# A change to a kernel

A Trainium2 kernel in raw Bass. Each change is traced through the code before it is run; then its result is given, and at the end why.

## The inputs

From the reference program:

~~~python
kernel_name = 'mk_gnn_resnorm_d4_gnn_r8_66adf8'
~~~

The reference program's inputs, by name, type and shape:

~~~text
x: float32 [6250, 64]
src: int32 [206250]
dst: int32 [206250]
edge_attr_16: float32 [206250, 16]
edge_attr_64: float32 [206250, 64]
edge_weight: float32 [206250]
L0_gnn_emb_ea: float32 [16, 64]
L0_gnn_Wl0: float32 [64, 64]
L0_gnn_bl0: float32 [64]
L0_gnn_Wr0: float32 [64, 64]
L0_gnn_Wl1: float32 [64, 64]
L0_gnn_bl1: float32 [64]
L0_gnn_Wr1: float32 [64, 64]
L0_gnn_Wl2: float32 [64, 64]
L0_gnn_bl2: float32 [64]
L0_gnn_Wr2: float32 [64, 64]
L1_gnn_W1_0: float32 [64, 64]
L1_gnn_W2_0: float32 [64, 64]
L1_gnn_W1_1: float32 [64, 64]
L1_gnn_W2_1: float32 [64, 64]
L3_gnn_W1: float32 [64, 64]
L3_gnn_as1: float32 [8, 8]
L3_gnn_ad1: float32 [8, 8]
L3_gnn_b1: float32 [64]
L3_gnn_W2: float32 [64, 64]
L3_gnn_as2: float32 [8, 8]
L3_gnn_ad2: float32 [8, 8]
L3_gnn_b2: float32 [64]
L3_gnn_W3: float32 [64, 64]
L3_gnn_as3: float32 [8, 8]
L3_gnn_ad3: float32 [8, 8]
L3_gnn_b3: float32 [64]
~~~

## The kernel

This version passes the check below. Parts that the changes do not touch are left out, as marked.

~~~python
import itertools
import numpy as np
import concourse.bass as bass
from concourse import mybir
from concourse.alu_op_type import AluOpType as ALU
from contextlib import ExitStack
F32 = mybir.dt.float32
B16 = mybir.dt.bfloat16
I32 = mybir.dt.int32
ACT = mybir.ActivationFunctionType
AX = mybir.AxisListType.X
N, E, D, EA, H, C = 6250, 206250, 64, 16, 8, 8
P = 128
G = 7
GE = G * P
NG = -(-E // GE)
EP = NG * GE
CH = 512
NCH = -(-(N + 64) // CH)
NP = NCH * CH
TC = CH // P
WIN = 32
SUB = P // H
NSUB = WIN // SUB
R = 3
RR = 6
ROW = D + H
BIG = float(2 ** 50)
EPS = 1e-5
SLOPE = 0.2
PARTS = 3
PART = NG // PARTS
TS = NP // P
GB = 4
SL = 112
MW = 120
NBK = 46
PC = 4
NPC = TS // PC
PW = D + 4
UB = 6
LEAD = 2
GR = 12
QUAD = P // WIN
QUADS = [QUAD, G - QUAD]
# ... lines 46 to 51 stand in the diff
assert TS == PC * NPC and TS == GC * NGC and NG == PARTS * PART and 2 * NG <= 512
assert N * 2521 < 1 << 24 and all(n * 2521 >> 17 == n // TS for n in range(N))
assert NG - GB * NBK == NBK + 1 and 0 <= NG - (GB + SAGE_GROUPS) * SAGE_BLOCKS < GB
assert SAGE_BLOCKS <= NBK
assert NBK % UB and SAGE_BLOCKS % UB and RR == UB and RR % R == 0 and RR * (NG // RR) < NG
def ds(start, size):
    return bass.ds(start, size)
def bc(ap, shape, axis):
    return ap.unsqueeze(axis).broadcast_to(shape)
class Sem:
    def __init__(self, handle):
        self.handle, self.base = handle, 0
    def at(self, count):
        return self.base + count
    def done(self, total):
        self.base += total
def due(count):
    return not isinstance(count, int) or count > 0
class Chain:
    def __init__(self, engine, sem):
        self.engine, self.sem, self.n, self.offset, self.per = engine, sem, 0, 0, 0
    def __call__(self, ins):
        self.n += 1
        ins.then_inc(self.sem.handle, 1)
        self.engine.wait_ge(self.sem.handle, self.sem.at(self.offset + self.n))
    def mark(self, ins):
        self.n += 1
        ins.then_inc(self.sem.handle, 1)
    def join(self):
        self.engine.wait_ge(self.sem.handle, self.sem.at(self.offset + self.n))
    def close(self):
        n, self.n = self.n, 0
        return n
def build(nc, A, out):
    ctx = ExitStack()
    with ctx:
        def sb(name, shape, dt=F32):
            return ctx.enter_context(nc.sbuf_tensor(name, shape, dt))
        def sem(name):
            return Sem(ctx.enter_context(nc.semaphore(name)))
        def dram(name, shape, dt=F32):
            return nc.dram_tensor(name, shape, dt, kind="Internal").ap()
        node_table = dram("node_table", (NP, D))
        gat_table = dram("gat_table", (NP, ROW))
        bins = dram("bins", ((NBK * SL + GB * GE) * TS, PW))
        adj = dram("adj", (NBK, P, TS * MW))
# ... lines 98 to 180 left out
        far_hot, cells, pays = lay(xT[:], [(RR, PC * MW), (RR, PC * PW), (RR, PC * PW)])
        near, turned, adj_out, attr64, attr_first, attr_bin = lay(work[:], [
            (R, PC * SLW // 2), (R, PC * P), (R, PC * MW), (R, G * D), (R, P), (GB, P)])
        near_later, attr_later, parts_later = lay(work[:], [(RR, PC * SLW // 2), (RR, P), (3, TS * D // 2)])
# ... lines 185 to 198 left out
        blocks = lay(work[:], [(NGC, GC * MW)])[0] + lay(xT[:], [(NGC, GC * MW)])[0]
# ... lines 200 to 211 left out
        both = spare_y[:, 0:GT * (TS + GT)].rearrange("p (j n) -> p j n", n=TS + GT)
# ... lines 213 to 230 left out
        scores = ctx.enter_context(nc.psum_tensor("scores", [P, 1024], F32))
        scores2 = ctx.enter_context(nc.psum_tensor("scores2", [P, 1024], F32))
        bank = {i: ctx.enter_context(nc.psum_tensor(f"bank{i}", [P, 512], F32)) for i in [4, 5, 6, 7]}
        bank[0], bank[1], bank[2], bank[3] = scores2[:, 0:512], scores2[:, 512:1024], scores[:, 0:512], scores[:, 512:1024]
# ... lines 235 to 259 left out
        names = ["bad_counted", "bad_summed", "ids_split", "bins_hot", "bins_counted", "meta_ready", "ranked", "slot_ready", "bin_ea_ready", "pay_ready",
                 "spread", "near_ready", "fetched", "joined", "cells_ready", "far_hot_ready", "weighed", "turned_ready", "adj_ready",
                 "adj_out_ready", "cells_summed", "accumulated", "auxsel_ready",
# ... lines 263 to 270 left out
        earlier = work[:, R * GE:R * GE + P]
# ... lines 272 to 281 left out
        with nc.Block() as block:
# ... lines 283 to 300 left out
            def _(ve):
# ... lines 302 to 322 left out
                link.mark(nc.vector.tensor_scalar(blockbase[:], counts[:, 0:NBK], float(SL * TS), None, ALU.mult))
# ... lines 324 to 347 left out
                link(nc.vector.tensor_scalar(clamped, placed, 1.0, float(MW), ALU.max, ALU.min))
# ... lines 349 to 406 left out
        def further(engine, group, window=None, closing=None, whole=0, opening=None):
# ... lines 408 to 439 left out
        def sum_further(name, table, attr, aux):
            n_load = 1 + attr + aux
            width = D + 1 if aux else D
            with nc.Block() as block:
# ... lines 444 to 467 left out
                def _(pe):
# ... lines 469 to 473 left out
                    def window(g, k, start):
# ... lines 475 to 480 left out
                        for j in range(G):
                            last = nc.tensor.matmul(bank[3][0:width, 0:WIN], msg[0][:, j, 0:width], sel[0][:, j, :],
# ... lines 483 to 486 left out
                def _(ve):
                    nc.vector.memset(shift[:], 0.0).then_inc(f_done.handle, 1)
                    def cleared():
                        settle(ve, nc.vector.memset(accT[0:width, :], 0.0))
# ... lines 491 to 505 left out
                    def window(g, k, start):
# ... lines 507 to 510 left out
                        w = accT[0:width, ds(start, WIN)]
                        settle(ve, nc.vector.tensor_tensor(w, w, bank[3][0:width, 0:WIN], ALU.add))
# ... lines 513 to 518 left out
        def gat_further(name):
            with nc.Block() as block:
# ... lines 521 to 571 left out
                def _(ac):
                    def group(g):
                        ac.wait_ge(f_rows.handle, (g + 1) * 16 * G)
                        ac.sem_inc(s_passed.handle, 1)
                        nc.scalar.activation(rep[:].rearrange("p j (a h) -> p j a h", h=H),
                                             bc(rows[0][:, :, D:ROW], [P, G, SUB, H], 2), ACT.Copy
                                             ).then_inc(f_rep.handle, 1)
                    def window(g, k, start):
# ... lines 580 to 588 left out
                        nc.scalar.activation(avm[:], bank[6][0:WIN, 64:64 + 2 * H], ACT.Copy).then_inc(token_scalar_tensor.handle, 1)
# ... lines 590 to 631 left out
                        ve.wait_ge(token_tensor_vector.handle, 1)
                        ve.sem_clear(token_tensor_vector.handle)
                        ed = bank[4][:, 0:G * 2 * H].rearrange("p (j v) -> p j v", v=2 * H)
                        settle(ve, nc.vector.tensor_tensor(z[:], rows[0][:, :, D:ROW], ed[:, :, 0:H], ALU.add))
                        settle(ve, nc.vector.scalar_tensor_tensor(z[:], z[:], SLOPE, z[:], ALU.mult, ALU.max))
                        settle(ve, nc.vector.tensor_tensor(z[:], z[:], ed[:, :, H:2 * H], ALU.subtract))
                        nc.vector.tensor_scalar(z[:], z[:], 0.0, None, ALU.min).then_inc(token_vector_scalar.handle, 1)
                        ve.wait_ge(token_scalar_vector.handle, 1)
                        ve.sem_clear(token_scalar_vector.handle)
                        nc.vector.tensor_tensor(msg[0][:, :, 0:D].rearrange("p j (h c) -> p j h c", c=C),
                                                     rows[0][:, :, 0:D].rearrange("p j (h c) -> p j h c", c=C),
                                                     bc(msg[0][:, :, D:ROW], [P, G, H, C], 3), ALU.mult).then_inc(token_vector_tensor.handle, 1)
                        ve.wait_ge(token_tensor_vector.handle, 1)
                        ve.sem_clear(token_tensor_vector.handle)
                        w = accT[0:ROW, ds(start, WIN)]
                        settle(ve, nc.vector.tensor_tensor(w, w, bank[5][0:ROW, 64:64 + WIN], ALU.mult))
                        settle(ve, nc.vector.tensor_tensor(w, w, bank[5][0:ROW, 0:WIN], ALU.add))
                    def closing(g):
                        nc.vector.memset(base_col[:], 0.0).then_inc(f_done.handle, 1)
                    further(ve, group, window, closing)
        def over_blocks(body, B):
            for b in range(UB):
                body(b, b, 0)
            def rest(fori):
                for b in range(UB, B):
                    body(b, b % UB, b // UB)
            return rest
        def after(b, u, it, n):
            return b + n, (u + n) % UB, it + (u + n) // UB
        def laps(per, u, it, j, ring):
            k = per * u + j
            return k % ring, it * (per * UB // ring) + k // ring
        def wait(engine, *pairs):
            some = [(s, c) for s, c in pairs if due(c)]
            for s, c in some:
                engine.wait_ge(s.handle, s.at(c))
            if any(not isinstance(c, int) for s, c in some):
                engine.sem_inc(s_passed.handle, 1)
        def sage_pass(name, table, nodes, B, per, first_pass=False):
            g0, n1 = GB * B, NG - GB * B
            width = D + 1 if first_pass else D
            attr_ring = attr_first if first_pass else attr_later
            AR = len(attr_ring)
# ... lines 675 to 682 stand in the diff
            assert len(at_plain) == per and 0 < n1 - per * B and (per == 1 or not first_pass) and (n1 - per * B == 1 or not first_pass)
            spares = n1 - per * B
            pieces = NPC * B
            cellf = [c.rearrange("p (k w) -> p k w", w=PW) for c in cells]
# ... lines 687 to 698 stand in the diff
                return (per + 1) * b + j - (max(0, b - B) if isinstance(b, int) else 0)
            def spare_spot(k):
                return (*after(B - 1, (B - 1) % UB, (B - 1) // UB, 1 + k // per), k % per)
            def spot(b, u, it, i, n):
                return (*after(b, u, it, (i + n) // NPC), (i + n) % NPC)
            def binned_ahead(b):
                return first_pass and not (isinstance(b, int) and b + LEAD >= B)
            with nc.Block() as block:
                @block.sync
                def _(sp):
                    def plain_loads(b, u, it, j):
                        n = per * b + j
                        a, lap = laps(per, u, it, j, AR)
                        wait(sp, (q["ea_ready"], n - AR + 1))
                        sp.dma_start(attr_ring[a][0:G * EA, :], A["attr16"][ds(n + g0, 1), :, :].rearrange("o k e -> (o k) e")
                                     ).then_inc(s_attr[a].handle, 16)
                    def source_load(b, u):
                        wait(sp, (q["ids_split"], b - 1))
                        sp.dma_start(ids[u % 2][:], A["src_cols"][:, ds(GT * b, GT)]).then_inc(s_ids[u % 2].handle, 16)
                    def bin_load(b, r):
                        m = GB * b + r
                        wait(sp, (q["bin_ea_ready"], m - GB + 1))
                        sp.dma_start(attr_bin[r][0:G * EA, :], A["attr16"][ds(m, 1), :, :].rearrange("o k e -> (o k) e")
                                     ).then_inc(s_attr_bin[r].handle, 16)
                    def aux_load(b, u, it, j):
                        g = (GB + per) * b + j
                        s, lap = laps(GB + per, u, it, j, R)
                        wait(sp, (q["aux_ready"], g - R + 1))
                        sp.dma_start(attr64[s], A["attr64"][ds(g, 1), :, :].rearrange("o p f -> (o p) f")
                                     ).then_inc(s_attr64[s].handle, 16)
                    def near_load(b, u, it, i):
                        qn = NPC * b + i
                        s, lap = laps(NPC, u, it, i, RR)
                        wait(sp, (q["fetched"], qn - RR + 1))
                        sp.dma_start(near_later[s], near_table[ds(b, 1), :, i * PC * SLW:(i + 1) * PC * SLW].rearrange("o p f -> (o p) f")
                                     ).then_inc(s_row[s].handle, 16)
                    def near_keep(b, u, it, i):
                        qn = NPC * b + i
                        s, lap = laps(NPC, u, it, i, R)
                        wait(sp, (q["near_ready"], qn + 1))
                        sp.dma_start(near_table[ds(b, 1), :, i * PC * SLW:(i + 1) * PC * SLW].rearrange("o p f -> (o p) f"), near[s]
                                     ).then_inc(s_row_kept[s].handle, 16)
                    def body(b, u, it):
                        ahead = after(b, u, it, LEAD)
                        for i in range(NPC):
                            if first_pass:
                                near_keep(b, u, it, i)
                            elif not (isinstance(b, int) and NPC * b + i + RR >= pieces):
# ... lines 747 to 770 left out
                    end = after(B - 1, (B - 1) % UB, (B - 1) // UB, 1)
# ... lines 772 to 780 left out
                def _(po):
# ... lines 782 to 786 left out
                            for j in range(G):
                                nc.gpsimd.indirect_dma_start(bins, bass.IndirectOffsetOnAxis(slots[u % 2][:, r * G + j:r * G + j + 1], 0),
                                                             binf[r][:, j, :], None).then_inc(s_binned[r].handle, 16)
                    def half(u, b):
                        return 16 * (b // 2 + 1) if isinstance(b, int) else 8 * (b - u % 2) + 16
                    def gather(b, u, it, j):
                        n = per * b + j
                        s, lap = laps(per, u, it, j, RR)
                        wait(po, (q["rows_free"], n - RR + 1))
                        for k in range(G):
                            nc.gpsimd.indirect_dma_start(rows[s][:, k, 0:D], None, table,
                                                         bass.IndirectOffsetOnAxis(listed_of(n + g0, k), 0)
                                                         ).then_inc(s_rows[s].handle, 16)
                    def body(b, u, it):
                        for j in range(per):
                            gather(b, u, it, j)
                        if binned_ahead(b):
                            scatter(b + LEAD, u + LEAD)
                    if first_pass:
                        for b in range(LEAD):
                            scatter(b, b)
                    for b in range(B):
                        body(b, b % UB, b // UB)
                    for k in range(spares):
                        gather(*spare_spot(k))
                @block.tensor
                def _(pe):
                    def spread_cells(qn, b, u, it, i):
                        s, lap = laps(NPC, u, it, i, RR)
                        wait(pe, (s_pays[s], 16 * lap + 16), (q["near_ready"], qn - 1))
                        for c in range(PC):
                            last = nc.tensor.matmul(spread[(NPC * u + i) % 2][:, c * SL:(c + 1) * SL], lo16[s][:, c, :].broadcast_to([SL, P]),
                                                    ident16[0:SL, 0:SL], start=True, stop=True)
                        last.then_inc(q["spread"].handle, 1)
                    def fetch(qn, b, u, it, i):
                        k = NPC * u + i
                        s, lap = laps(NPC, u, it, i, RR)
                        found = near[k % R] if first_pass else near_later[s]
                        wait(pe, (q["near_ready"], qn + 1) if first_pass else (s_row[s], 16 * lap + 16), (q["joined"], qn - JR + 1))
                        for c in range(PC):
                            for n, part_of in enumerate(nodes):
                                last = nc.tensor.matmul(joint[k % JR][0:SLW, c * D:(c + 1) * D], found[:, c * SLW:(c + 1) * SLW],
                                                        part_of[:, i * PC + c, :], start=n == 0, stop=n == 2)
# ... lines 830 to 838 stand in the diff
                        qn, k = NPC * b + i, NPC * u + i
                        wait(pe, (q["cells_ready"], qn + 1), (q["far_hot_ready"], qn + 1),
                             *([(q["accumulated"], (per + 1) * (b - SR + 1))] if i == 0 else []))
                        for c in range(PC):
                            last = nc.tensor.matmul(sums[u % SR][0:width, 0:MW], cellf[k % RR][0:SL, c, 0:width],
                                                    far_hot[k % RR][0:SL, c * MW:(c + 1) * MW],
                                                    start=i == 0 and c == 0, stop=i == NPC - 1 and c == PC - 1)
                        last.then_inc(q["cells_summed"].handle, 1)
                    def spot_before(b, u, it, i):
                        return (b, u, i - 1) if i else (*after(b, u, it, -1)[:2], NPC - 1)
                    def plain_ea(b, u, it, j):
                        n = per * b + j
                        a, lap = laps(per, u, it, j, AR)
                        wait(pe, (s_attr[a], 16 * lap + 16), (q["rows_free"], n - len(ea_banks) + 1),
                             *([(q["pay_ready"], GB * (b + LEAD) + 2 if binned_ahead(b) else GB * B)] if first_pass else []))
                        nc.tensor.matmul(ea_banks[n_of(u, j) % len(ea_banks)][:, 0:G * D], attr_ring[a][0:G * EA, :], emb[:], start=True, stop=True
                                         ).then_inc(q["ea_ready"].handle, 1)
                    def n_of(u, j):
                        return per * u + j
                    def plain_sums(b, u, it, j):
                        n = per * b + j
                        s, lap = laps(per, u, it, j, RR)
                        wait(pe, (q["msg_ready"], n + 1), (q["sel_ready"], n + 1),
                             (q["accumulated"], acc_of(b, j) - (1 if j == 0 and not (isinstance(b, int) and b > B) else 0)))
                        for c in range(G):
                            last = nc.tensor.matmul(plain_sum, msg[s % R][:, c, 0:width], sel[s % R][:, c, :],
                                                    start=c == 0, stop=c == G - 1)
                        last.then_inc(q["sum_ready"].handle, 1)
                    def plain_before(b, u, it, j):
                        return (b, u, it, j - 1) if j else (*after(b, u, it, -1), per - 1)
                    def two_before(b, u, it, i):
                        return (b, u, i - 2) if i > 1 else (*after(b, u, it, -1)[:2], NPC + i - 2)
                    def plain_event(b, u, it, j):
                        plain_ea(b, u, it, j)
                        if not (first_pass or isinstance(b, int) and b == 0 and j == 0):
                            plain_sums(*plain_before(b, u, it, j))
                    def bin_event(b, u, r):
                        m = GB * b + r
                        if r == 0:
                            wait(pe, (q["pay_ready"], m), (q["bins_counted"], b + 1))
                            nc.tensor.matmul(rank_sum, earlier16[:], in_bins[:], start=True, stop=True).then_inc(q["ranked"].handle, 1)
                        wait(pe, (s_attr_bin[r], 16 * (b + 1)), (q["pay_ready"], m),
                             *([(q["slot_ready"], b + 1)] if r == 1 else []), *([(q["rows_free"], b - LEAD + 1)] if r == 2 else []))
                        nc.tensor.matmul(bank[0][:, 0:G * D], attr_bin[r][0:G * EA, :], emb[:], start=True, stop=True
                                         ).then_inc(q["bin_ea_ready"].handle, 1)
                    def aux_event(b, u, it, j):
                        g = (GB + per) * b + j
                        s, lap = laps(GB + per, u, it, j, R)
                        wait(pe, (s_attr64[s], 16 * lap + 16), (q["auxsel_ready"], g + 1), (q["auxacc_done"], g))
                        k = (GB + per) * u + j
                        for c in range(G):
                            last = nc.tensor.matmul(aux_sum, attr64[s][:, c * D:(c + 1) * D], aux_sel[k % 2][:, c, :],
                                                    start=c == 0, stop=c == G - 1)
                        last.then_inc(q["aux_ready"].handle, 1)
                    def body(b, u, it):
                        ahead = after(b, u, it, LEAD)
                        for i in range(NPC):
                            qn, k = NPC * b + i, NPC * u + i
                            if first_pass and not (isinstance(b, int) and qn + 2 >= pieces):
                                spread_cells(qn + 2, *spot(b, u, it, i, 2))
                            fetch(qn, b, u, it, i)
                            if first_pass:
                                if i in at_bin and binned_ahead(b):
                                    bin_event(ahead[0], ahead[1], at_bin.index(i))
                                if i in at_aux:
                                    aux_event(b, u, it, at_aux.index(i))
                            if i in at_plain:
                                plain_event(b, u, it, at_plain.index(i))
                            if first_pass and i == at_sums:
                                plain_sums(b, u, it, 0)
# ... lines 909 to 915 stand in the diff
                                        continue
                                    if n and k == flush[n - 1]:
                                        continue
                                    add_cells(*spot_before(b, u, it, k))
                    if first_pass:
                        for b in range(LEAD):
                            for r in range(GB):
                                bin_event(b, b, r)
                        spread_cells(0, 0, 0, 0, 0)
                        spread_cells(1, 0, 0, 0, 1)
                    over_blocks(body, B)(pe.Fori)
# ... lines 927 to 933 stand in the diff
                    if first_pass:
                        aux_event(*end, 0)
                    plain_sums(*spare_spot(spares - 1))
                @block.vector
                def _(ve):
                    link = Chain(ve, s_ve)
                    ready_further(ve)
                    def near_cells(qn, b, u, it, i):
                        k = NPC * u + i
                        s, lap = laps(NPC, u, it, i, R)
                        wait(ve, (q["spread"], qn + 1), (q["fetched"], qn - R + 1), (s_row_kept[s], 16 * lap))
                        nc.vector.tensor_scalar(near[k % R].rearrange("p (c m) -> p c m", m=SLW)[:, :, 0:SL], spread[k % 2][:, 0:PC * SL].rearrange("p (c m) -> p c m", m=SL), part1[:], None, ALU.is_equal).then_inc(q["near_ready"].handle, 1)
                    def far_cells(qn, s, lap):
                        wait(ve, (s_pays[s], 16 * lap + 16), (q["cells_summed"], qn - RR + 1), *([(q["adj_ready"], qn - RR + 1)] if first_pass else []))
                        nc.vector.tensor_tensor(far_hot[s][0:SL, :].rearrange("p (c m) -> p c m", m=MW), bc(counts[0:SL, 1:MW + 1], [SL, PC, MW], 1),
                                                bc(payf[s][0:SL, :, D + 1], [SL, PC, MW], 2), ALU.is_equal).then_inc(q["far_hot_ready"].handle, 1)
                    def join(qn, k, s):
                        wait(ve, (q["fetched"], qn + 1), (q["cells_summed"], qn - RR + 1))
                        nc.vector.tensor_tensor(cellf[s][0:SL, :, 0:D], joint[k % JR][0:SL, 0:PC * D].rearrange("p (c d) -> p c d", d=D),
                                                payf[s][0:SL, :, 0:D], ALU.add).then_inc(q["joined"].handle, 1)
                    def turned_cells(qn, k, s):
                        wait(ve, (q["adj_ready"], qn - R + 1))
                        nc.vector.tensor_tensor(turned[k % R][0:SL, :].rearrange("p (c m) -> p c m", m=P), bc(counts[0:SL, 1:P + 1], [SL, PC, P], 1),
                                                bc(payf[s][0:SL, :, D], [SL, PC, P], 2), ALU.is_equal).then_inc(q["turned_ready"].handle, 1)
                    def add_block(b, u):
                        base = ve.value_load(first_i[0:1, ds(GB * b, 1)], min_val=0, max_val=N)
                        w = accT[0:width, ds(base, MW)]
                        wait(ve, (q["cells_summed"], NPC * (b + 1)), (q["accumulated"], (per + 1) * (b + 1) - 1))
                        nc.vector.tensor_tensor(w, w, sums[u % SR][0:width, 0:MW], ALU.add).then_inc(q["accumulated"].handle, 1)
                    def plain_add(b, u, it, j):
                        n = per * b + j
                        s, lap = laps(per, u, it, j, RR)
                        wait(ve, (q["sum_ready"], n - R + 1))
                        nc.vector.tensor_tensor(sel[s % R][:], bc(iota[:], [P, G, WIN], 1), bc(drel[:, ds(n + g0, 1), :].rearrange("p o j -> p (o j)"), [P, G, WIN], 2),
                                                ALU.is_equal).then_inc(q["sel_ready"].handle, 1)
                        wait(ve, (s_rows[s], 16 * G * (lap + 1)), (q["ea_ready"], n + 1))
                        nc.vector.tensor_tensor(msg[s % R][:, :, 0:D], rows[s][:, :, 0:D],
                                                ea_banks[(per * u + j) % len(ea_banks)][:, 0:G * D].rearrange("p (j d) -> p j d", d=D), ALU.add
                                                ).then_inc(q["rows_free"].handle, 1)
                    def plain_accumulate(b, u, it, j):
                        n = per * b + j
                        s, lap = laps(per, u, it, j, RR)
                        base = ve.value_load(first_i[0:1, ds(n + g0, 1)], min_val=0, max_val=N)
                        w = accT[0:width, ds(base, WIN)]
                        wait(ve, (q["sum_ready"], n + 1), (q["accumulated"], acc_of(b, j)))
                        nc.vector.tensor_tensor(w, w, plain_sum, ALU.add).then_inc(q["accumulated"].handle, 1)
# ... lines 980 to 1021 left out
                    def aux_accumulate(g):
# ... lines 1023 to 1025 left out
                        nc.vector.tensor_tensor(w, w, aux_sum, ALU.add).then_inc(q["auxacc_done"].handle, 1)
                    def body(b, u, it):
                        ahead = after(b, u, it, LEAD)
                        for i in range(NPC):
                            qn, k = NPC * b + i, NPC * u + i
                            s, lap = laps(NPC, u, it, i, RR)
                            if i == add_at and not (isinstance(b, int) and b == 0):
# ... lines 1033 to 1053 left out
                        nc.vector.tensor_tensor(sooner, bc(counts[:, 0:GT], [P, GT, GT], 1), bc(counts[:, 0:GT], [P, GT, GT], 2), ALU.is_lt)
                        for b in range(LEAD):
                            split(b, b)
                            place(b, b)
                    if first_pass:
                        near_cells(0, 0, 0, 0, 0)
                        near_cells(1, 0, 0, 0, 1)
                    over_blocks(body, B)(ve.Fori)
                    end = after(B - 1, (B - 1) % UB, (B - 1) // UB, 1)
                    plain_event(*end, 0)
                    add_block(B - 1, (B - 1) % UB)
                    if first_pass:
                        aux_event(*end, 0)
                        aux_accumulate(NG - 1)
                    for k in range(1, spares):
                        plain_add(*spare_spot(k))
                        plain_accumulate(*spare_spot(k - 1))
                    plain_accumulate(*spare_spot(spares - 1))
                @block.scalar
                def _(ac):
                    def blank(b, u):
                        wait(ac, (s_blank[u % 2], 16 * (b // 2) if isinstance(b, int) else 8 * (b - u % 2)))
                        width8 = TS * PW // 8
                        ac.dma_start(stored[ds(b, 1), :, :].rearrange("o p (c f) -> (o p) c f", c=8),
                                     bc(zeros[0:SL, 0:width8], [SL, 8, width8], 1)).then_inc(s_blank[u % 2].handle, 16)
                    def weigh(qn, k, s):
                        wait(ac, (q["turned_ready"], qn + 1))
                        for c in range(PC):
                            w = turned[k % R][0:SL, c * P:(c + 1) * P]
                            last = nc.scalar.activation(w, w, ACT.Copy, scale=payf[s][0:SL, c, D + 2:D + 3])
                        last.then_inc(q["weighed"].handle, 1)
                    def cells_load(b, u, it, i):
                        qn = NPC * b + i
                        s, lap = laps(NPC, u, it, i, RR)
                        if first_pass and i == 0:
                            wait(ac, *[(s_binned[r], 16 * G * (b + 1)) for r in range(GB)])
                        wait(ac, (q["weighed" if first_pass else "joined"], qn - RR + 1))
                        ac.dma_start(pays[s][0:SL, :], stored[ds(b, 1), :, i * PC * PW:(i + 1) * PC * PW].rearrange("o p f -> (o p) f")
                                     ).then_inc(s_pays[s].handle, 16)
                    def rectify(qn, s):
                        wait(ac, (q["joined"], qn + 1))
                        nc.scalar.activation(cellf[s][0:SL, :, 0:D], cellf[s][0:SL, :, 0:D], ACT.Relu).then_inc(q["cells_ready"].handle, 1)
                    def keep(b, u, it, i):
# ... lines 1097 to 1103 stand in the diff
                        m = GB * b + r
                        wait(ac, (q["bin_ea_ready"], m + 1), (s_binned[r], 16 * G * b), (q["meta_ready"], b + 1))
                        nc.scalar.activation(binf[r][:, :, 0:D], bank[0][:, 0:G * D].rearrange("p (j d) -> p j d", d=D), ACT.Copy)
                        nc.scalar.activation(binf[r][:, :, D:PW], meta[u % 2][:, r * G:(r + 1) * G, :], ACT.Copy).then_inc(q["pay_ready"].handle, 1)
                    def plain_event(b, u, it, j):
                        n = per * b + j
                        s, lap = laps(per, u, it, j, RR)
                        wait(ac, (q["rows_free"], n + 1))
                        nc.scalar.activation(msg[s % R][:, :, 0:D], msg[s % R][:, :, 0:D], ACT.Relu).then_inc(q["msg_ready"].handle, 1)
                    def body(b, u, it):
                        ahead = after(b, u, it, LEAD)
                        if first_pass and not (isinstance(b, int) and b + LEAD + 1 >= B):
                            blank(b + LEAD + 1, u + LEAD + 1)
                        for i in range(NPC):
                            qn, k = NPC * b + i, NPC * u + i
                            s, lap = laps(NPC, u, it, i, RR)
                            if first_pass and i in at_bin and binned_ahead(b):
                                pack(ahead[0], ahead[1], at_bin.index(i))
                            if i - plain_after in at_plain:
                                plain_event(b, u, it, at_plain.index(i - plain_after))
                            rectify(qn, s)
                            if first_pass:
                                weigh(qn, k, s)
                                if i > 1:
                                    keep(b, u, it, i - 2)
                                elif not (isinstance(b, int) and b == 0):
                                    keep(*after(b, u, it, -1), NPC + i - 2)
                            if not (isinstance(b, int) and qn + RR >= pieces):
                                cells_load(*spot(b, u, it, i, RR))
                    if first_pass:
                        for b in range(LEAD + 1):
                            blank(b, b)
                        for b in range(LEAD):
                            for r in range(GB):
                                pack(b, b, r)
                    for i in range(RR):
                        cells_load(0, 0, 0, i)
                    over_blocks(body, B)(ac.Fori)
                    end = after(B - 1, (B - 1) % UB, (B - 1) // UB, 1)
                    if first_pass:
                        keep(*after(*end, -1), NPC - 2)
                        keep(*after(*end, -1), NPC - 1)
# ... lines 1146 to 1157 left out
            for x in (["spread", "near_ready"] if first_pass else []) + ["fetched", "joined", "cells_ready", "far_hot_ready", "cells_summed"]:
# ... lines 1159 to 1169 left out
        def overflow():
            with nc.Block() as block:
                @block.vector
                def _(ve):
                    link = Chain(ve, s_ve)
                    link(nc.vector.tensor_reduce(bad[:, 0:1], maxrank[:], AX, ALU.max))
                    nc.vector.tensor_scalar(bad16[:], bad[:, 0:1], float(SL), None, ALU.is_ge).then_inc(q["bad_counted"].handle, 1)
# ... lines 1177 to 1186 left out
        def gin_pass(name, table, nodes):
# ... lines 1188 to 1190 left out
            plain_sum = bank[7][0:D, 0:WIN]
            with nc.Block() as block:
# ... lines 1193 to 1203 left out
                def _(ac):
                    def load(b, u, it):
                        for i in range(NGC):
                            s, lap = laps(NGC, u, it, i, NBL)
                            wait(ac, (q["cells_summed"], NGC * b + i - NBL + 1))
                            ac.dma_start(blocks[s], adj[ds(b, 1), :, i * GC * MW:(i + 1) * GC * MW].rearrange("o p f -> (o p) f")
# ... lines 1210 to 1212 left out
                def _(pe):
                    def plain_sums(n, s):
                        wait(pe, (q["msg_ready"], n + 1), (q["sel_ready"], n + 1),
                             (q["accumulated"], 2 * n - 1))
                        for c in range(G):
                            last = nc.tensor.matmul(plain_sum, msg[s % R][:, c, 0:D], sel[s % R][:, c, :],
                                                    start=c == 0, stop=c == G - 1)
                        last.then_inc(q["sum_ready"].handle, 1)
                    def body(b, u, it):
                        for i in range(NGC):
                            s, lap = laps(NGC, u, it, i, NBL)
                            wait(pe, (s_block[s], 16 * lap + 16), *([(q["accumulated"], 2 * (b - 1))] if i == 0 else []))
                            for c in range(GC):
                                last = nc.tensor.matmul(sums[u % 2][0:D, 0:MW], nodes[:, i * GC + c, :], blocks[s][:, c * MW:(c + 1) * MW],
# ... lines 1227 to 1234 left out
                def _(ve):
# ... lines 1236 to 1244 left out
                    def accumulate(n, s):
# ... lines 1246 to 1248 left out
                        nc.vector.tensor_tensor(w, w, plain_sum, ALU.add).then_inc(q["accumulated"].handle, 1)
                    def add_block(b, u):
                        base = ve.value_load(first_i[0:1, ds(GB * b, 1)], min_val=0, max_val=N)
                        w = accT[0:D, ds(base, MW)]
                        wait(ve, (q["cells_summed"], NGC * (b + 1)), (q["accumulated"], 2 * b + 1))
                        nc.vector.tensor_tensor(w, w, sums[u % 2][0:D, 0:MW], ALU.add).then_inc(q["accumulated"].handle, 1)
                    def body(b, u, it):
                        plain_add(b, u, it)
                        if not (isinstance(b, int) and b == 0):
                            accumulate(b - 1, (u - 1) % UB)
# ... lines 1259 to 1261 left out
                    accumulate(B - 1, (B - 1) % UB)
                    add_block(B - 1, (B - 1) % UB)
                    accumulate(B, B % UB)
# ... lines 1265 to 1282 left out
        def by_tile(b, width=D):
            return b[:, 0:TC * width].rearrange("p (t d) -> p t d", d=width)
        def to_nodes(b, src, rhs, width):
            for t in range(TC):
                last = nc.tensor.matmul(b[:, t * width:(t + 1) * width], src[:, t * P:(t + 1) * P], rhs,
# ... lines 1288 to 1319 left out
        def sage_dense(i):
            last_one = i == 2
            with nc.Block() as block:
# ... lines 1323 to 1397 left out
                def _(ac):
                    if i == 0:
                        nc.scalar.activation(auxT[0:1, :], accT[D:D + 1, :], ACT.Copy).then_inc(q["kept"].handle, 1)
                        ac.wait_ge(q["kept"].handle, q["kept"].at(1))
                        for c in range(NCH):
                            ac.wait_ge(q["back_ready"].handle, q["back_ready"].at(c + 1))
                            nc.scalar.activation(chunk(accT, HI, c), flat(turns_out[c % 2][HI, :]), ACT.Copy).then_inc(q["kept"].handle, 1)
# ... lines 1405 to 1408 left out
                    def middle(c):
                        ac.wait_ge(q["rest_ready"].handle, q["rest_ready"].at(c + 1))
                        nc.scalar.activation(Y_parts[1][:, c * TC:(c + 1) * TC, :], rests[c % 3], ACT.Copy).then_inc(q["middle_ready"].handle, 1)
                    for c in range(NCH):
                        if last_one:
                            root(ac, c + 1)
                        else:
                            ac.wait_ge(q["tile_ready"].handle, q["tile_ready"].at(c + 1))
                            nc.scalar.activation(Y_parts[0][:, c * TC:(c + 1) * TC, :], Y[:, c * TC:(c + 1) * TC, :], ACT.Copy
# ... lines 1418 to 1493 left out
        def attend_act(ac, c):
            ac.wait_ge(q["scored"].handle, q["scored"].at(c + 1))
            nc.scalar.activation(chunk(xT, slice(0, H), c), flat(score_of[c % 2][D:D + H, :]), ACT.Copy)
            nc.scalar.activation(chunk(auxT, slice(0, H), c), flat(score_of[c % 2][D + 32:D + 32 + H, :]), ACT.Copy
# ... lines 1498 to 1511 left out
        def gin_dense1():
            with nc.Block() as block:
# ... lines 1514 to 1575 left out
                def _(ac):
                    def back(c):
# ... lines 1578 to 1580 left out
                        nc.scalar.activation(xbufs[c % 2], bank[3][LO, :], ACT.Copy).then_inc(q["x_ready"].handle, 1)
# ... lines 1582 to 1705 left out
        def gat_pass(name):
# ... lines 1707 to 1722 left out
            with nc.Block() as block:
# ... lines 1724 to 1796 left out
                def _(ac):
# ... lines 1798 to 1817 left out
                    def repeat(g, s, it):
# ... lines 1819 to 1821 left out
                        nc.scalar.activation(reps[s % 2].rearrange("p j (a h) -> p j a h", h=H),
                                             bc(rows[s][:, :, D:ROW], [P, G, SUB, H], 2), ACT.Copy
# ... lines 1824 to 2022 left out
~~~

## The check

Each version is built for the chip and then run in the instruction-level simulator with its race detector on. The run must end, and the outputs must be finite and agree with the reference within bounds. A version can fail by a data race, a semaphore race, a deadlock, NaN or inf, wrong values, a read of memory that it has not written, or a refusal by the build. The simulator fills memory that was never written with NaN and refuses most reads of bytes that still belong to an earlier tile.

## Change 1, to the kernel above

~~~diff
--- before.py
+++ after.py
@@ -46,6 +46,7 @@
 BLOADS = 16 * (1 + len(QUADS))
 SAGE_BLOCKS, SAGE_GROUPS = 38, 2
 SLW = P
+LAG = 3
 LISTED = NG - GB * SAGE_BLOCKS
 GC = 13
 NGC = TS // GC
@@ -675,8 +676,8 @@
             ea_banks = [bank[0]] if first_pass else [bank[0], bank[1]]
             at_plain = [5] if first_pass else [2, 8]
             at_sums = 8
-            flush = [0, 3, 7, 12] if first_pass else [3, 7, 12]
-            add_at = 2 if first_pass else 4
+            flush = [3, 7, 12]
+            add_at = LAG if first_pass else 4
             plain_after = 0 if first_pass else 1
             at_bin = [1, 4, 7, 10]
             at_aux = [2, 4, 6, 9, 11]
@@ -687,12 +688,12 @@
             payf = [c.rearrange("p (k w) -> p k w", w=PW) for c in pays]
             lo16 = [c.bitcast(B16).rearrange("p (k w) -> p k w", w=2 * PW)[0:SL, :, 2 * D + 1:2 * D + 2] for c in pays]
             binf = [c.rearrange("p (j w) -> p j w", w=PW) for c in pay]
-            spread, adj_sum = [bank[2], bank[1]], bank[4]
-            joint = [bank[3]] if first_pass else [bank[3], bank[4], bank[2]]
+            spread, adj_sums = [bank[2], bank[1]], [bank[4], bank[7]]
+            joint = [bank[3], bank[6]] if first_pass else [bank[3], bank[4], bank[2]]
             sums = [bank[5]] if first_pass else [bank[5], bank[7]]
             JR, SR = len(joint), len(sums)
-            plain_sum = bank[6][0:width, 0:WIN]
-            aux_sum = bank[7][D:P, 0:WIN]
+            plain_sum = bank[3][0:width, 2 * P:2 * P + WIN] if first_pass else bank[6][0:width, 0:WIN]
+            aux_sum = bank[3][D:P, 3 * P:3 * P + WIN]
             rank_sum = bank[0][:, G * D:G * D + TS]
             stored = bins[0:NBK * SL * TS, :].rearrange("(b p t) w -> b p (t w)", p=SL, t=TS)
             def acc_of(b, j):
@@ -830,9 +831,9 @@
                         last.then_inc(q["fetched"].handle, 1)
                     def adjacency(b, u, i):
                         qn, k = NPC * b + i, NPC * u + i
-                        wait(pe, (q["weighed"], qn + 1), (q["far_hot_ready"], qn + 1), (q["adj_out_ready"], qn))
+                        wait(pe, (q["weighed"], qn + 1), (q["far_hot_ready"], qn + 1), (q["adj_out_ready"], qn - 1))
                         for c in range(PC):
-                            last = nc.tensor.matmul(adj_sum[:, c * MW:(c + 1) * MW], turned[k % R][0:SL, c * P:(c + 1) * P],
+                            last = nc.tensor.matmul(adj_sums[k % 2][:, c * MW:(c + 1) * MW], turned[k % R][0:SL, c * P:(c + 1) * P],
                                                     far_hot[k % RR][0:SL, c * MW:(c + 1) * MW], start=True, stop=True)
                         last.then_inc(q["adj_ready"].handle, 1)
                     def add_cells(b, u, i):
@@ -909,7 +910,9 @@
                             begun = isinstance(b, int) and b == 0
                             if first_pass and not (begun and i < 2):
                                 adjacency(*two_before(b, u, it, i))
-                            if i in flush:
+                            if first_pass and not (begun and i < LAG):
+                                add_cells(*((b, u, i - LAG) if i >= LAG else (b - 1, (u - 1) % UB, NPC + i - LAG)))
+                            if not first_pass and i in flush:
                                 n = flush.index(i)
                                 for k in range(flush[n - 1] if n else 0, i + 1):
                                     if n == 0 and k == 0 and begun:
@@ -927,7 +930,8 @@
                     if first_pass:
                         adjacency(B - 1, (B - 1) % UB, NPC - 2)
                         adjacency(B - 1, (B - 1) % UB, NPC - 1)
-                    add_cells(B - 1, (B - 1) % UB, NPC - 1)
+                    for i in range(NPC - (LAG if first_pass else 1), NPC):
+                        add_cells(B - 1, (B - 1) % UB, i)
                     end = after(B - 1, (B - 1) % UB, (B - 1) // UB, 1)
                     for k in range(spares):
                         plain_event(*spare_spot(k))
@@ -1097,7 +1101,7 @@
                         qn = NPC * b + i
                         s, lap = laps(NPC, u, it, i, R)
                         wait(ac, (q["adj_ready"], qn + 1), (s_kept[s], 16 * lap))
-                        nc.scalar.activation(adj_out[s], adj_sum[:, 0:PC * MW], ACT.Copy).then_inc(q["adj_out_ready"].handle, 1)
+                        nc.scalar.activation(adj_out[s], adj_sums[(NPC * u + i) % 2][:, 0:PC * MW], ACT.Copy).then_inc(q["adj_out_ready"].handle, 1)
                         wait(ac, (q["adj_out_ready"], qn + 1))
                         ac.dma_start(adj[ds(b, 1), :, i * PC * MW:(i + 1) * PC * MW].rearrange("o p f -> (o p) f"), adj_out[s]).then_inc(s_kept[s].handle, 16)
                     def pack(b, u, r):
~~~

### Trace

1. The hunks in diff order.
   - `LAG = 3` is new.
   - `flush` becomes `[3, 7, 12]` for both passes, and first-pass `add_at` goes from 2 to 3.
   - First-pass PSUM map: `adj_sums` = banks 4 and 7, and `joint` = banks 3 and 6. `plain_sum` moves to bank 3 columns 256 to 287, and `aux_sum` to bank 3 columns 384 to 415.
   - `adjacency` waits `adj_out_ready` for `qn - 1` and writes `adj_sums[k % 2]`.
   - The first-pass TensorE body calls `add_cells` once per spot, three spots behind.
   - The TensorE tail adds the last three cells instead of one.
   - `keep` reads `adj_sums[(NPC * u + i) % 2]`.

2. Sizes. NG is 231, TS is 52 and NPC is 13. The first pass has per = 1. NG - GB*NBK = 47 = NBK + 1 fits its assert of one spare, so B = 46 and there are 598 pieces.

3. Do the bank 3 columns overlap? `fetch` writes `joint[k % JR][0:SLW, c * D:(c + 1) * D]` for c below 4, which is columns 0 to 255. `plain_sum` has 65 rows at 256 to 287, and `aux_sum` has rows 64 to 127 at 384 to 415. All are disjoint and below 512. The aux output still starts at partition 64, as it did in bank 7.

4. Can a `start=True` of `fetch` damage an open sum in bank 3? The Trainium skill (PSUM page) says `first_mm` clears bits over the whole bank in the written quadrants and leaves the data. Only a group with matmuls still to come would lose. `plain_sums` issues its seven matmuls in one loop, `aux_event` does the same, and each c of `fetch` closes its three before the next c. TensorE matmuls run in program order, so no bank 3 group is open when another starts. The finished sums keep their data.

5. Is the reuse of each joint bank ordered? `fetch(qn)` waits `joined` at qn - JR + 1 = qn - 1, so `join(qn - 2)` has read that bank. The parity of k against qn: k = 13u + i, and six blocks make 78, which is even, so k % 2 follows qn % 2 across laps. qn = 78 gives u = 0, i = 0, k = 0 and bank 3; qn = 77 gives k = 77 and bank 6. `join` uses `joint[k % JR]` with its own k. Ordered.

6. Plain and aux reuse. `plain_sums(b)` waits `accumulated` at 2b - 1. The increments run plain 0, block 0, plain 1, block 1, as the waits 2b in `plain_accumulate` and 2b + 1 in `add_block` force, so plain b - 1 has been read. `aux_event` waits `auxacc_done` for g. The same bytes are never rewritten early.

7. VectorE may read `plain_sum` or `aux_sum` in bank 3 while TensorE runs an even `fetch` into columns 0 to 255. No printed wait orders these. The skill's PSUM page says disjoint columns of one bank and quadrant still collide on silicon. Would the check report it? The passing code has the same shape in bank 0. In `bin_event` at r = 0 the matmul into `rank_sum` signals `ranked`, and the next matmul writes bank 0 columns 0 to 447 after waiting only for `s_attr_bin` and `pay_ready`. The wait for `slot_ready` comes only at r = 1. The consumer of `rank_sum` is among the lines left out, but it can only read after `ranked`, so that pair is unordered at bank level. The passing run therefore suggests a detector that compares bytes. This stays the main residual risk.

8. Two adjacency banks. `adjacency(q)` waits `adj_out_ready` at q - 1, so `keep(q - 2)` has emptied the bank of equal parity. q = 2 waits for 1, which `keep(0)` gives. `keep` at spot (b, 0) gets `after(b, u, it, -1)` and piece 11. With u = 5 its index is 76 % 2 = 0, and `two_before` gives 13*5 + 11 = 76 as well. Writer and reader agree. Bank 7 lost its aux use and bank 6 its plain use in this pass; `sums` uses bank 5 alone.

9. Are all cells added once and in order? Block 0 starts at i = 3 with piece 0, and i = 12 adds piece 9. Block 1 at i = 0, 1, 2 adds (0, 10), (0, 11), (0, 12), and i = 3 adds (1, 0). In a block past the first six, u = 0 gives `(u - 1) % UB` = 5, so k = 65 + 10 = 75 with slot 3. Piece number 13*5 + 10 = 75 also has slot 3, and 78 % 6 = 0 keeps later laps aligned. The tail adds 10, 11, 12 of block 45, since spot 597 added piece 9. For later passes the range is (12, 13), the old single call, and `flush` is unchanged there.

10. The bank 5 group. `add_cells(b, 0)` waits `accumulated` for 2b, which is `add_block(b - 1)`. VectorE issues that at spot 3, waiting `cells_summed` for 13b. TensorE reaches 13b at the end of its spot 2, before it blocks at spot 3. With `add_at` at 3 the hand-over needs nothing beyond TensorE's spot 2.

11. Does TensorE's spot 2 need VectorE work from spot 3 onwards? Take b = 1, qn = 15. `fetch(15)` needs `joined` 14, so join 13. `adjacency(13)` needs `weighed` 14 and `adj_out_ready` 12, and `keep(11)` is issued at the scalar spot (1, 0). `add_cells(12)` needs `cells_ready` 13. All come from earlier spots. The spread for 17 needs near 15; the printed prologue makes near 0 and 1, which fits a lead of two. The aux event at i = 2 and the `bins_counted` wait at i = 1 depend on VectorE body lines that are left out. No printed line places them after spot 3.

12. Do the rings survive the longer lag? `far_cells(q)` and `join(q)` wait `cells_summed` at q - 5, so piece q - 6 is added; TensorE does that at spot q - 3. In these `cells_summed` waits VectorE blocks only on TensorE spots three behind it. `turned` has ring 3 and waits `adj_ready` at q - 2, so adjacency q - 3, issued at spot q - 1. That lag is unchanged. `pays` may be reloaded before a late `add_cells`, but that call reads only `cellf` and `far_hot`, both guarded by `cells_summed`.

13. The tail. After cells 10 to 12, the spare plain event, the aux event and `plain_sums` follow. `plain_sums` waits `accumulated` at 92 - 1 = 91, which is 46 plain and 45 block additions. `add_block(45)` waits `cells_summed` 598 and `accumulated` 91, and the tail provides the 598. VectorE's preceding spare event needs `ea_ready`, which TensorE issues after those cells without needing block 45. No cycle.

14. Semaphores keep one incrementing engine each: `adj_out_ready` from ScalarE, `joined` and `accumulated` from VectorE. Only thresholds changed, and each still covers the bytes reused. Operands stay legal, with PSUM outputs inside one bank.

15. Weighing. No certain fault appears. The riskiest access is the VectorE read of `plain_sum` in bank 3 beside an even `fetch`. Its bytes are closed by the column split and by the `accumulated` wait, while its bank-level overlap matches the bank 0 pattern that already passes. Next is a possible deadlock through VectorE lines left out before `add_at`. The forecast is a pass.

Verdict before the run: it passes the check (chance of passing: 80 in 100).

### Result

The version failed with a data race.

~~~text
PsumBankConflict: PSUM bank conflict (core 0): DVE READ(scores) and the earlier PE WRITE(scores) both use PSUM bank 1, partitions 64-95, and nothing orders them: the earlier instruction is PE instruction #80 and engine DVE is only synchronized with PE instructions through #73.
Prior Instruction I-7844 :  PE Matmult out=[dt.float32@scores_set+66432:[[1024, 64], [1, 32]]] in=[dt.float32@scratch_set+2096:[[3104, 128], [1, 32]], dt.float32@work_set+4128:[[8064, 128], [1, 64]]] start_tensor_calc=False stop_tensor_calc=True tile_size=(128, 64) tile_position=(0, 64)  update:S[aux_ready]++1
Current Instruction I-31390 : DVE TensorTensor wait:S[fetched]>=3 out=[dt.float32@xT_set+3424:[[6656, 112], [68, 4], [1, 64]]] in=[dt.float32@scores_set+512:[[1024, 112], [1, 256]], dt.float32@xT_set+5056:[[6656, 112], [68, 4], [1, 64]]] op=AluOpType.add  update:S[joined]++1
~~~

## Why change 1 failed

Another version passed the same check. Against the failing version:

~~~diff
--- before.py
+++ after.py
@@ -688,12 +688,12 @@
             payf = [c.rearrange("p (k w) -> p k w", w=PW) for c in pays]
             lo16 = [c.bitcast(B16).rearrange("p (k w) -> p k w", w=2 * PW)[0:SL, :, 2 * D + 1:2 * D + 2] for c in pays]
             binf = [c.rearrange("p (j w) -> p j w", w=PW) for c in pay]
-            spread, adj_sums = [bank[2], bank[1]], [bank[4], bank[7]]
-            joint = [bank[3], bank[6]] if first_pass else [bank[3], bank[4], bank[2]]
+            spread, adj_sum = [bank[2], bank[1]], bank[4]
+            joint = [bank[3]] if first_pass else [bank[3], bank[4], bank[2]]
             sums = [bank[5]] if first_pass else [bank[5], bank[7]]
             JR, SR = len(joint), len(sums)
-            plain_sum = bank[3][0:width, 2 * P:2 * P + WIN] if first_pass else bank[6][0:width, 0:WIN]
-            aux_sum = bank[3][D:P, 3 * P:3 * P + WIN]
+            plain_sum = bank[6][0:width, 0:WIN]
+            aux_sum = bank[7][D:P, 0:WIN]
             rank_sum = bank[0][:, G * D:G * D + TS]
             stored = bins[0:NBK * SL * TS, :].rearrange("(b p t) w -> b p (t w)", p=SL, t=TS)
             def acc_of(b, j):
@@ -831,9 +831,9 @@
                         last.then_inc(q["fetched"].handle, 1)
                     def adjacency(b, u, i):
                         qn, k = NPC * b + i, NPC * u + i
-                        wait(pe, (q["weighed"], qn + 1), (q["far_hot_ready"], qn + 1), (q["adj_out_ready"], qn - 1))
+                        wait(pe, (q["weighed"], qn + 1), (q["far_hot_ready"], qn + 1), (q["adj_out_ready"], qn))
                         for c in range(PC):
-                            last = nc.tensor.matmul(adj_sums[k % 2][:, c * MW:(c + 1) * MW], turned[k % R][0:SL, c * P:(c + 1) * P],
+                            last = nc.tensor.matmul(adj_sum[:, c * MW:(c + 1) * MW], turned[k % R][0:SL, c * P:(c + 1) * P],
                                                     far_hot[k % RR][0:SL, c * MW:(c + 1) * MW], start=True, stop=True)
                         last.then_inc(q["adj_ready"].handle, 1)
                     def add_cells(b, u, i):
@@ -1101,7 +1101,7 @@
                         qn = NPC * b + i
                         s, lap = laps(NPC, u, it, i, R)
                         wait(ac, (q["adj_ready"], qn + 1), (s_kept[s], 16 * lap))
-                        nc.scalar.activation(adj_out[s], adj_sums[(NPC * u + i) % 2][:, 0:PC * MW], ACT.Copy).then_inc(q["adj_out_ready"].handle, 1)
+                        nc.scalar.activation(adj_out[s], adj_sum[:, 0:PC * MW], ACT.Copy).then_inc(q["adj_out_ready"].handle, 1)
                         wait(ac, (q["adj_out_ready"], qn + 1))
                         ac.dma_start(adj[ds(b, 1), :, i * PC * MW:(i + 1) * PC * MW].rearrange("o p f -> (o p) f"), adj_out[s]).then_inc(s_kept[s].handle, 16)
                     def pack(b, u, r):
~~~

The first-pass `joint` kept `bank[3]` for even pieces, and `aux_sum = bank[3][D:P, 3 * P:3 * P + WIN]` joined it. In block 0 at `i` = 2, TensorE runs `fetch(2)`, which raises `fetched` to 3, and then `aux_event` because 2 is in `at_aux`. Its waits are on `s_attr64`, `auxsel_ready` and `auxacc_done`; none covers `joined`. VectorE's `join` waits only for `fetched` >= 3 and reads `scores` from column 512. The seven aux matmuls account for the gap from PE #73 to #80. The offset 66432 is partition 64, column 896, so column 384 of bank 3 (the message's bank 1).

The join reads partitions 0 to 111 and the aux sum writes 64 to 127. Columns are disjoint, but the rule, stated in the message and in the Trainium skill's PSUM page, is bank and quadrant.

Hunk 1 cures it: `aux_sum` returns to `bank[7]`, `plain_sum` to `bank[6]`, and bank 3 holds only joints, whose next `fetch` waits for `joined`. A chip would be harmed: that page reports a collision error and wrong data for a TensorE write beside a VectorE read at disjoint columns.

The trace in hindsight. Step 7 went wrong. It named the bank-level rule, then set it aside because the passing code has "the same shape" in bank 0, and took this to suggest a detector that compares bytes. The printed `bin_event` lines do not show an unordered read there: the reader of `rank_sum` is not among them and may wait for more than `ranked`, for example `bin_ea_ready`, so nothing could be inferred about the checker. The skill page pointed the other way. Step 15 repeated the error when it called the access closed by the column split and forecast a pass.

Step 7 also looked only at VectorE reading `plain_sum` or `aux_sum` beside a `fetch`. The reported pair is the reverse: `join` reading `joint` beside the aux write. Listing the waits of `aux_event` against `wait(ve, (q["fetched"], qn + 1), ...)` at `i` = 2 shows it at once. `plain_sums` at `at_sums` = 8 likely has the same gap against the join of piece 8 (not run).

Step 3 closed on columns alone and step 6 on "the same bytes", both too narrow. Step 14's claim that each threshold "still covers the bytes reused" missed the bank. The fault suspected in step 7 is absent from the passing version, where these sums leave bank 3.

To carry over. When a change packs several PSUM results into one bank at disjoint columns, check every TensorE write to that bank against every other engine's read of it by bank and 32-partition quadrant, in both directions. Do not infer a byte-level checker from a pattern whose reader is not in view.
